# A change to a kernel

A Trainium2 kernel in raw Bass. Each change is traced through the code before it is run; then its result is given, and at the end why.

## The reference

~~~python
import numpy as np
import jax
import jax.numpy as jnp
def _softmax(x, axis=-1):
    return jax.nn.softmax(x, axis=axis)
def _gelu(x):
    return jax.nn.gelu(x, approximate=True)
def _silu(x):
    return jax.nn.silu(x)
def _sigmoid(x):
    return jax.nn.sigmoid(x)
def _layernorm(x, axis=-1, eps=1e-05):
    m = jnp.mean(x, axis=axis, keepdims=True)
    v = jnp.var(x, axis=axis, keepdims=True)
    return (x - m) / jnp.sqrt(v + eps)
def _scatter_add(tgt, idx, src, axis=0):
    return tgt.at[idx].add(src)
def _segment_sum(src, seg, n):
    return jax.ops.segment_sum(src, seg, n)
kernel_name = 'mk_gnn_resnorm_d2_gnn_r32_9b8321'
def setup_inputs(seed: int=0):
    np.random.seed(seed)
    _w = jnp.asarray
    def _rec_inputs():
        import jax
        import jax.numpy as jnp
        _gk = jax.random.key(seed)
        x = -0.0003713 + 1 * jax.random.normal(jax.random.fold_in(_gk, 1), (3125, 128), jnp.float32)
        _s = jax.random.randint(jax.random.fold_in(_gk, 2), (50000,), 0, 3125, jnp.int32)
        _d = jax.random.randint(jax.random.fold_in(_gk, 3), (50000,), 0, 3125, jnp.int32)
        _loop = jnp.arange(3125, dtype=jnp.int32)
        src = jnp.concatenate([_s, _d, _loop])
        dst = jnp.concatenate([_d, _s, _loop])
        _o = jnp.argsort(dst, stable=True)
        src = src[_o]
        dst = dst[_o]
        edge_type_8 = jax.random.randint(jax.random.fold_in(_gk, 13), (103125,), 0, 8, jnp.int32)
        edge_weight = jax.random.uniform(jax.random.fold_in(_gk, 14), (103125,), jnp.float32, 0.0, 1)
        return (x, src, dst, edge_type_8, edge_weight)
    x, src, dst, edge_type_8, edge_weight = _rec_inputs()
    def _L0_gnn_setup():
        import jax, jax.numpy as jnp
        import numpy as np
        N = 3125
        E = 50000
        D = 128
        L = 3
        OUT = 128
        key = jax.random.key(seed)
        ks = jax.random.split(key, 6)
        x = jax.random.normal(ks[0], (N, D), dtype=jnp.float32)
        edge_index = jax.random.randint(ks[1], (2, E), 0, N, dtype=jnp.int64)
        s = 1.0 / np.sqrt(D)
        conv_w = jax.random.normal(ks[2], (L, D, D), dtype=jnp.float32) * s
        conv_b = jax.random.normal(ks[3], (L, D), dtype=jnp.float32) * 0.01
        lin_w = jax.random.normal(ks[4], (OUT, D * (L + 1)), dtype=jnp.float32) * (1.0 / np.sqrt(D * (L + 1)))
        lin_b = jax.random.normal(ks[5], (OUT,), dtype=jnp.float32) * 0.01
        return {'x': x, 'edge_index': edge_index, 'conv_w': conv_w, 'conv_b': conv_b, 'lin_w': lin_w, 'lin_b': lin_b}
    _L0_gnn_all = _L0_gnn_setup()
    _L0_gnn_in = {k: v for k, v in _L0_gnn_all.items() if k in ('conv_w', 'conv_b', 'lin_w', 'lin_b')}
    del _L0_gnn_all
    def _L1_gnn_setup():
        import jax, jax.numpy as jnp
        import numpy as np
        N_NODES = 50000
        N_EDGES = 25000
        N_RELS = 8
        N_BASES = 4
        IN_FEAT = 128
        OUT_FEAT = 128
        key = jax.random.key(seed)
        k = jax.random.split(key, 7)
        x = jax.random.normal(k[0], (N_NODES, IN_FEAT), dtype=jnp.float32)
        edge_norm = jax.random.uniform(k[1], (N_EDGES,), dtype=jnp.float32)
        bases = jax.random.normal(k[2], (N_BASES, IN_FEAT, OUT_FEAT), dtype=jnp.float32) * 0.05
        w_comp = jax.random.normal(k[3], (N_RELS, N_BASES), dtype=jnp.float32)
        edge_src = jax.random.randint(k[4], (N_EDGES,), 0, N_NODES, dtype=jnp.int32)
        edge_dst = jax.random.randint(k[5], (N_EDGES,), 0, N_NODES, dtype=jnp.int32)
        edge_type = jax.random.randint(k[6], (N_EDGES,), 0, N_RELS, dtype=jnp.int32)
        return {'x': x, 'edge_norm': edge_norm, 'bases': bases, 'w_comp': w_comp, 'edge_src': edge_src, 'edge_dst': edge_dst, 'edge_type': edge_type}
    _L1_gnn_all = _L1_gnn_setup()
    _L1_gnn_in = {k: v for k, v in _L1_gnn_all.items() if k in ('bases', 'w_comp')}
    del _L1_gnn_all
    return {'x': x, 'src': src, 'dst': dst, 'edge_type_8': edge_type_8, 'edge_weight': edge_weight, 'L0_gnn_conv_w': _L0_gnn_in['conv_w'], 'L0_gnn_conv_b': _L0_gnn_in['conv_b'], 'L0_gnn_lin_w': _L0_gnn_in['lin_w'], 'L0_gnn_lin_b': _L0_gnn_in['lin_b'], 'L1_gnn_bases': _L1_gnn_in['bases'], 'L1_gnn_w_comp': _L1_gnn_in['w_comp']}
def reference(x, src, dst, edge_type_8, edge_weight, L0_gnn_conv_w, L0_gnn_conv_b, L0_gnn_lin_w, L0_gnn_lin_b, L1_gnn_bases, L1_gnn_w_comp):
    import jax
    import jax.numpy as jnp
    def _L0_gnn_ref(x, edge_index, conv_w, conv_b, lin_w, lin_b):
        import jax, jax.numpy as jnp
        import numpy as np
        N = 3125
        E = 50000
        D = 128
        L = 3
        OUT = 128
        n = x.shape[0]
        loop = jnp.arange(n, dtype=edge_index.dtype)
        src = jnp.concatenate([edge_index[0], loop])
        dst = jnp.concatenate([edge_index[1], loop])
        deg = jax.ops.segment_sum(jnp.ones_like(src, dtype=x.dtype), dst, num_segments=n)
        dinv = jnp.where(deg > 0, jax.lax.rsqrt(deg), 0.0)
        norm = (dinv[src] * dinv[dst])[:, None]
        def gcn_conv(h, W, b):
            hw = h @ W.T
            msg = hw[src] * norm
            agg = jax.ops.segment_sum(msg, dst, num_segments=n)
            return agg + b
        h_list = [x]
        for l in range(conv_w.shape[0]):
            h = jax.nn.elu(gcn_conv(h_list[l], conv_w[l], conv_b[l]))
            h = h + h_list[l]
            h_list.append(h)
        node_repr = jnp.concatenate(h_list, axis=1)
        return node_repr @ lin_w.T + lin_b
    def _L1_gnn_ref(x, edge_norm, bases, w_comp, edge_src, edge_dst, edge_type):
        import jax, jax.numpy as jnp
        import numpy as np
        N_NODES = 50000
        N_EDGES = 25000
        N_RELS = 8
        N_BASES = 4
        IN_FEAT = 128
        OUT_FEAT = 128
        N = x.shape[0]
        R = w_comp.shape[0]
        W = jnp.einsum('rb,bio->rio', w_comp, bases)
        msg = x[edge_src] * edge_norm[:, None]
        seg = edge_type * N + edge_dst
        agg = jax.ops.segment_sum(msg, seg, num_segments=R * N)
        agg = agg.reshape(R, N, -1)
        out = jnp.einsum('rni,rio->no', agg, W)
        return out
    edge_index = jnp.stack([src, dst])
    x = _layernorm(x + _L0_gnn_ref(x, edge_index, L0_gnn_conv_w, L0_gnn_conv_b, L0_gnn_lin_w, L0_gnn_lin_b), axis=-1)
    x = _layernorm(x + _L1_gnn_ref(x, edge_weight, L1_gnn_bases, L1_gnn_w_comp, src, dst, edge_type_8), axis=-1)
    return x
_drawn_inputs = setup_inputs
def setup_inputs(seed=0):
    import zlib
    import numpy as np
    out = dict(_drawn_inputs(seed))
    spreads = {}
    factors = {'L0_gnn_conv_b': 3.571, 'L0_gnn_lin_b': 3.657}
    for name, (base, spread) in spreads.items():
        noise = np.random.default_rng([zlib.crc32(name.encode()), seed]).standard_normal(out[name].shape)
        drawn = base * np.exp(spread * noise) if base else spread * noise
        out[name] = jnp.asarray(drawn.astype(out[name].dtype))
    for name, factor in factors.items():
        out[name] = (out[name] * factor).astype(out[name].dtype)
    return out
~~~

## The kernel

This version passes the check below. Parts that the changes do not touch are left out, as marked.

~~~python
import concourse.bass as bass
from concourse import mybir
from contextlib import ExitStack
def build_program(nc, x, src, dst, etype, eweight, conv_w, conv_b, lin_w, lin_b, bases, w_comp, out):
    fp32, bf16 = mybir.dt.float32, mybir.dt.bfloat16
    i32, u32 = mybir.dt.int32, mybir.dt.uint32
    ALU = mybir.AluOpType
    ACT = mybir.ActivationFunctionType
    AX = mybir.AxisListType
    ds = bass.ds
    P = 128
    N, D = x.shape
    E = src.shape[0]
    LAYERS = conv_w.shape[0]
    RELS, NB = w_comp.shape
    BLK = 125
    NBLK = N // BLK
    ROWL = E // BLK
    TILES = -(-E // P)
    TPB = 33
    BT = 3
    TB = TPB // BT
    AHEAD = 4
    GB = [0, 12, 24, TPB]
    DN = 64
    DH = 16
    SN = N - DN * DH
    NCHK = -(-SN // P)
    LNODES = SN - P * (NCHK - 1)
    LTILES = -(-(LNODES * TPB) // P) + 6
    TS = TPB * (NCHK - 1) + LTILES
    PAIRS = DH * DN // 2
    DC = TS + TS % 2
    EC = DC + PAIRS
    QD = 8
    CODES = 2 * NBLK
    PG = PAIRS // P
    assert NCHK == DH + 1 and DN == 8 * QD and PAIRS == P * PG
    PADN = 4095
    assert N == NBLK * BLK and E == ROWL * BLK and 0 < LNODES <= P
    BW = 5
    QW = BW * NBLK
    WIN = 256
    WUSE = WIN - 1
    UB = 5
    NBUK = UB * P
    SSTEP = 165
    NSMP = E // SSTEP // BLK
    GRP = 4
    GN = GRP * BW
    NGRP = -(-(N // BW) // GRP)
    CH = 480
    GPC = CH // GN
    NCH = -(-N // CH)
    LASTG = NGRP - GPC * (NCH - 1)
    CW = [CH] * (NCH - 1) + [N - CH * (NCH - 1)]
    SW = [CH] * (NCH - 1) + [LASTG * GN]
    COFF = [CH * NBLK * c for c in range(NCH)]
    ADJ = COFF[-1] + NBLK * SW[-1]
    UBT = 4
    NUB = -(-NBLK // UBT)
    WN = 48
    WBACK = 21
    LO = [P * j // TPB - WBACK for j in range(TPB)]
    MAGIC = 12582912.0
    EPS = 1e-5
    BIG = 6 * P
    TAILR = TILES - BIG
    LEFT = E - (TILES - 1) * P
    ctx = ExitStack()
    with ctx:
        def sb(name, shape, dt):
            return ctx.enter_context(nc.sbuf_tensor(name, shape, dt))
        def sem(name):
            return ctx.enter_context(nc.semaphore(name))
        ps = ctx.enter_context(nc.psum_tensor("ps", [P, 8, 512], fp32))
# ... lines 77 to 97 left out
        def carve(byte, cols, dt, size):
            return arena[:, byte // 2:(byte + cols * size) // 2].bitcast(dt)
# ... lines 100 to 105 left out
        EW = UB * WIN
# ... lines 107 to 112 left out
        RAW = 7 * P
# ... lines 114 to 124 left out
        SLOTS = 4
# ... lines 126 to 136 left out
        OHC = 2 * P * GRP * 2
# ... lines 138 to 142 left out
        RB = CH * NBLK * 2
# ... lines 144 to 158 left out
        coef = carve(2 * RB + 12544, NB * EC, fp32, 4).rearrange("p (b t) -> p b t", b=NB)
        sD = [carve(at, DN * NB * NBLK, fp32, 4).rearrange("p (m n) -> p m n", n=DN) for at in (23104, 78144)]
        xb = carve(103744, NBLK * D, fp32, 4).rearrange("p (s d) -> p s d", s=NBLK)
        acc = carve(116544, NB * P, fp32, 4)
        carry = carve(118592, NB * P, fp32, 4)
        aggf = carve(120640, NB * P, fp32, 4).rearrange("p (b n) -> p b n", b=NB)
        aggD = carve(122688, NB * DN, fp32, 4).rearrange("p (b n) -> p b n", b=NB)
        bnst = carve(123712, UBT * 8, fp32, 4).rearrange("p (t s) -> p t s", t=UBT)
        mv = carve(123840, NBLK * 2, fp32, 4).rearrange("p (t s) -> p t s", s=2)
        rstd = carve(124064, NBLK, fp32, 4)
# ... lines 169 to 176 left out
        gat = carve(127360, TPB * D, fp32, 4).rearrange("p (j d) -> p j d", j=TPB)
        zeros = arena[:, 144256 // 2:144256 // 2 + 512]
# ... lines 179 to 181 left out
        MS = 4
        mov = hT[:, 0:MS * BT * NB * WN].rearrange("p (s i b w) -> p s i b w", s=MS, i=BT, b=NB)
# ... lines 184 to 204 left out
        table_d = nc.dram_tensor("table_scratch", [N, D], fp32, kind="Internal").ap()
        dinv_d = nc.dram_tensor("dinv_scratch", [NBUK * BW], fp32, kind="Internal").ap()
        start_d = nc.dram_tensor("start_scratch", [NBUK * BW], fp32, kind="Internal").ap()
        edge_d = [nc.dram_tensor(f"edge_scratch{a}", [P, TILES], dt, kind="Internal").ap()
                  for a, dt in enumerate((fp32, u32, fp32, fp32, fp32))]
        h_d = [nc.dram_tensor(f"h_scratch{l}", [P, N], fp32, kind="Internal").ap() for l in range(LAYERS)]
        x1_d = nc.dram_tensor("x1_scratch", [N, D], fp32, kind="Internal").ap()
# ... lines 212 to 259 left out
        s_x1r = sem("x1_rows_loaded")
# ... lines 261 to 275 left out
        s_se = sem("quad_copied")
# ... lines 277 to 287 left out
        s_mu = sem("tiles_done")
        s_zero = sem("zeros_made")
        s_fold = sem("chunk_folded")
        s_af = sem("chunk_sum_ready")
        s_fin = sem("chunk_transformed")
        s_fv = sem("chunk_variance")
        s_fs = sem("chunk_std")
# ... lines 295 to 325 left out
        NJ = 2 + 8 + NCH + 6
        def cover(j):
            need = min(N, (j + 1) * UBT * BLK)
            return -(-need // CH)
        def blocks_of(j):
            return range(UBT * j, min(NBLK, UBT * (j + 1)))
        def agg_bank(l, c):
            return c % 3 if l == 0 else c % 5
        block = ctx.enter_context(nc.Block())
        GC = UBT * BLK
        GW = [min(N, GC * (c + 1)) - GC * c for c in range(NUB)]
        PASSES = 1 + LAYERS + NB
        def general_sp(sp):
            sp.wait_ge(s_x1d, 16 * NUB)
            sp.wait_ge(s_zero, 4)
            sp.dma_start(hT[:, :], h_d[0]).then_inc(e_ld, 16)
            for t, a in ((g_dst, 4), (g_src, 1), (g_w, 3), (g_ty, 2)):
# ... lines 343 to 372 left out
        def general_act(act):
            act.wait_ge(e_mm, TILES + 1)
            for c in range(NUB):
                ins = nc.scalar.activation(dinv_all[:, GC * c:GC * c + GW[c]], ps[:, c, 0:GW[c]], ACT.Sqrt, bias=onesf[:, 0:1])
                ins.then_inc(e_sq, 1)
            for l in range(LAYERS):
                for c in range(NUB):
                    act.wait_ge(e_min, NUB * l + c + 1)
                    nc.scalar.activation(work[:, 1, 0:GW[c]], work[:, 1, 0:GW[c]], ACT.Exp).then_inc(e_exp, 1)
            for r in range(2):
                act.wait_ge(e_var, r + 1)
                nc.scalar.activation(g_std[0:BLK, 0:NBLK], g_mv[0:BLK, :, 1], ACT.Sqrt, bias=epst[0:BLK, 0:1]).then_inc(e_std, 1)
        def general_dve(dve, link):
            V = nc.vector
# ... lines 387 to 396 left out
            def onehots(p):
                with dve.Fori(0, TILES) as t:
                    dve.wait_ge(e_mm, t + ((TILES + 1) * p + 1))
                    if p > 0:
                        V.tensor_copy(g_idx1[:, 0:1], g_src[:, ds(t, 1)]).then_inc(e_idx, 1)
                    if p <= LAYERS:
                        V.tensor_scalar(g_hot[:, :], g_iota[:, :], g_dst[:, ds(t, 1)], None, ALU.is_equal).then_inc(e_hot, 1)
                    else:
                        co = g_coef[:, ds(t, 1), p - 1 - LAYERS]
                        V.tensor_scalar(g_hot[:, :], g_iota[:, :], g_dst[:, ds(t, 1)], co, ALU.is_equal, ALU.mult).then_inc(e_hot, 1)
                dve.wait_ge(e_mm, (TILES + 1) * (p + 1))
# ... lines 408 to 433 left out
            def take(n, j, into):
                b0, nb = blocks_of(j)[0], len(blocks_of(j))
                dve.wait_ge(e_lin, NUB * n + j + 1)
                o = into[0:BLK, b0:b0 + nb, :]
                V.tensor_tensor(o, ps[0:BLK, 7, 0:nb * D].rearrange("p (s d) -> p s d", d=D), o, ALU.add).then_inc(e_lc, 1)
            def norm(r, v):
                for s in range(NBLK):
                    link(V.bn_stats(g_bn[0:BLK, 0:6], v[0:BLK, s, :]))
                    ins = V.bn_aggr(g_mv[0:BLK, s, :], g_bn[0:BLK, 0:6])
                    ins.then_inc(e_var, 1) if s == NBLK - 1 else link(ins)
                dve.wait_ge(e_std, r + 1)
                link(V.reciprocal(g_std[0:BLK, 0:NBLK], g_std[0:BLK, 0:NBLK]))
                for s in range(NBLK):
                    ins = V.tensor_scalar(v[0:BLK, s, :], v[0:BLK, s, :], g_mv[0:BLK, s, 0:1], g_std[0:BLK, s:s + 1], ALU.subtract, ALU.mult)
                    ins.then_inc((e_x1, e_y)[r], 1) if s == NBLK - 1 else link(ins)
# ... lines 449 to 464 left out
        def general_pe(pe):
            T = nc.tensor
            pe.wait_ge(e_io, 3)
            pe.wait_ge(e_ld, 16 * 8)
            def tiles(p):
                with pe.Fori(0, TILES) as t:
                    if p > 0:
                        pe.wait_ge(e_ga[p - 1], t * 16 + 16)
                    pe.wait_ge(e_hot, t + (TILES * p + 1))
                    for c in range(NUB):
                        last = T.matmul(ps[:, c, 0:GW[c]], g_rows[:, :], g_hot[:, GC * c:GC * c + GW[c]],
                                        start=False, stop=False, skip_group_check=True)
                    last.then_inc(e_mm, 1)
            def clear():
                for c in range(NUB):
                    last = T.matmul(ps[:, c, 0:GW[c]], g_zero[:, :], g_iota[:, 0:GW[c]],
                                    start=True, stop=False, skip_group_check=True)
                last.then_inc(e_mm, 1)
# ... lines 483 to 521 left out
        def _(sp):
# ... lines 523 to 574 left out
            FULL = P * (NCHK - 1)
# ... lines 576 to 600 left out
        def _(pool):
            for a in range(4):
                nc.gpsimd.memset(raws[a][:, 6, :], PADN if a == 0 else 0).then_inc(s_pad, 1)
            nc.gpsimd.iota(thr[:, :], pattern=[[BW, NBUK]], base=0, channel_multiplier=0, allow_small_or_imprecise_dtypes=True).then_inc(s_iota, 1)
            nc.gpsimd.iota(thr_g[:, :], pattern=[[BW * P, UB]], base=0, channel_multiplier=BW, allow_small_or_imprecise_dtypes=True).then_inc(s_iota, 1)
            nc.gpsimd.iota(iota_f[:, :], pattern=[[1, P]], base=0, channel_multiplier=-1, allow_small_or_imprecise_dtypes=True).then_inc(s_iota, 1)
            nc.gpsimd.iota(iota_v[:, :, :], pattern=[[1, P], [0, 2]], base=0, channel_multiplier=0, allow_small_or_imprecise_dtypes=True).then_inc(s_iota, 1)
            nc.gpsimd.iota(baseT[:, :], pattern=[[P, TILES]], base=0, channel_multiplier=0, allow_small_or_imprecise_dtypes=True).then_inc(s_iota, 1)
            nc.gpsimd.memset(ones[:, :], 1.0).then_inc(s_const, 1)
            nc.gpsimd.memset(onesf[:, :], 1.0).then_inc(s_const, 1)
# ... lines 611 to 637 left out
            nc.gpsimd.iota(nodeD[:, :].rearrange("p (h q) -> p h q", h=DH), pattern=[[DN, DH], [2, DN // 2]],
                           base=SN, channel_multiplier=0, allow_small_or_imprecise_dtypes=True).then_inc(s_nid, 1)
            pool.wait_ge(s_wpos, 1)
            pool.wait_ge(s_agg, NCH + 1)
# ... lines 642 to 648 left out
                nc.gpsimd.tensor_copy(rawDf[a][:, :, :], rawD[a][:, :, :]).then_inc(s_wflt, 1)
            pool.wait_ge(s_agg, NCH * (LAYERS - 1) + 5)
            nc.gpsimd.iota(iota_w[:, :], pattern=[[1, CODES]], base=0, channel_multiplier=0, allow_small_or_imprecise_dtypes=True).then_inc(s_zero, 1)
            nc.gpsimd.memset(carry[:, :], 0.0).then_inc(s_zero, 1)
            pool.wait_ge(s_agg, NCH * (LAYERS - 1) + 6)
            nc.gpsimd.iota(iota_l[:, :], pattern=[[1, BLK]], base=0, channel_multiplier=0, allow_small_or_imprecise_dtypes=True).then_inc(s_zero, 1)
            nc.gpsimd.memset(zeros[:, :], 0.0).then_inc(s_zero, 1)
            pool.wait_ge(s_flag, 1)
            covered = pool.value_load(flag[0:1, 0:1], min_val=0, max_val=1)
            with pool.If(covered == 1):
                def gathers(c, first, count=TPB):
                    for g in range(sum(1 for a in GB if a < count)):
                        pool.wait_ge(s_idx, 3 * c + g + 1)
                        pool.wait_ge(s_x1d, 16 * NUB)
                        for j in range(GB[g], min(count, GB[g + 1])):
                            q = j // BT
                            if j % BT == 0:
                                if not first or q:
                                    pool.wait_ge(s_pch, c * TB + q)
                                if not first or q > AHEAD:
                                    pool.wait_ge(s_mu, c * TB + (q - AHEAD))
                                nc.gpsimd.tensor_tensor(fst[:, 12:13], epst[:, 0:1], epst[:, 0:1], ALU.add).then_inc(s_pch, 1)
                            nc.gpsimd.indirect_dma_start(out=gat[:, j, :], out_offset=None, in_=x1_d,
                                                         in_offset=bass.IndirectOffsetOnAxis(ap=idxg[:, j:j + 1], axis=0)).then_inc(s_g[j // BT], 16)
                gathers(0, True)
                with pool.Fori(1, NCHK - 1) as c:
# ... lines 675 to 679 left out
        def _(act):
# ... lines 681 to 685 left out
            def take(dest, rows, cols):
                nonlocal n
                act.wait_ge(s_job, n + 1)
                nc.scalar.copy(dest, ps[0:rows, n % 7, 0:cols]).then_inc(s_ev, 1)
                n += 1
# ... lines 691 to 716 left out
            def write_block(c, i, slot):
                region = adj[:, COFF[c]:COFF[c] + NBLK * SW[c]].rearrange("p (s n) -> p s n", s=NBLK)
                k = GPC * c + 2 * i + slot
                act.wait_ge(s_blk, k + 1)
                at = i * (2 * GN) + slot * GN
                nc.scalar.copy(region[:, :, at:at + GN], ps[:, 3 + k % SLOTS, 0:GN * NBLK].rearrange("p (n s) -> p s n", s=NBLK), saturate=False).then_inc(s_ach, 1)
                counts = ps[:, 3 + k % SLOTS, 0:GN * NBLK]
                nc.scalar.activation(above[k % SLOTS], counts, ACT.Relu, bias=minus7[:, 0:1], accum_out=over[:, k:k + 1]).then_inc(s_adj, 1)
            def parts(l, t):
                if t < NUB:
                    b0, nb = blocks_of(t)[0], len(blocks_of(t))
                    act.wait_ge(s_uf, NUB * l + t + 1)
                    nc.scalar.copy(u[0:BLK, b0:b0 + nb, 0, :], work[0:BLK, t % 3, 0:nb * D].rearrange("p (s d) -> p s d", d=D)).then_inc(s_hi, 1)
                if 0 < t <= NUB:
                    b0, nb = blocks_of(t - 1)[0], len(blocks_of(t - 1))
                    act.wait_ge(s_r1, NUB * l + t)
                    nc.scalar.copy(u[0:BLK, b0:b0 + nb, 1, :], work[0:BLK, (t - 1) % 3, 0:nb * D].rearrange("p (s d) -> p s d", d=D)).then_inc(s_mid, 1)
            def exps(l, c):
                act.wait_ge(s_rd, 2 * NCH * l + 2 * c + 2)
                nc.scalar.activation(work[:, 1, 0:CW[c]], work[:, 1, 0:CW[c]], ACT.Exp).then_inc(s_exp, 1)
# ... lines 737 to 761 left out
            for j in range(NUB + 1):
# ... lines 763 to 766 left out
                if j > 0:
                    b0, nb = blocks_of(j - 1)[0], len(blocks_of(j - 1))
                    act.wait_ge(s_shift, j)
                    for q in range(b0, b0 + nb):
                        ins = nc.scalar.activation(xb[0:BLK, q, :], xb[0:BLK, q, :], ACT.Identity, bias=shift[0:BLK, q:q + 1], scale=rstd[0:BLK, q:q + 1])
                        ins.then_inc(s_x1, 1) if q == b0 + nb - 1 else ins.then_inc(s_ach, 1)
            act.wait_ge(s_flag, 1)
            covered = act.value_load(flag[0:1, 0:1], min_val=0, max_val=1)
            with act.If(covered == 1):
                act.wait_ge(s_zero, 4)
                nc.scalar.copy(ps[:, 4, 0:CODES], iota_w[:, :]).then_inc(s_iw, 1)
                def onehots(c, k):
                    for i in range(4):
                        ins = nc.scalar.activation(hotD[:, k % 2, i, :], iota_l[:, :], ACT.Abs, bias=nloD[:, ds(c * (4 * QD) + (4 * k + i), 1)])
                        if i == 3:
                            ins.then_inc(s_abs, 1)
                        else:
                            ins.then_inc(s_ach, 1)
                    act.wait_ge(s_abs, c * QD + (k + 1))
                    hq = hotD[:, k % 2, :, :].rearrange("p i v -> p (i v)")
                    nc.scalar.activation(hq, hq, ACT.Relu, bias=onesf[:, 0:1], scale=-1.0).then_inc(s_ho, 1)
                def evict(c, k, half):
                    for w in range(2):
                        act.wait_ge(s_sb, c * (2 * QD) + (2 * k + w + 1))
                        at = 8 * k + 4 * w
                        o = sD[half][0:BLK, :, at:at + 4].rearrange("p m (n t) -> p m n t", t=2)
                        nc.scalar.copy(o, ps[0:BLK, 6 + w, 0:2 * NB * CODES].rearrange("p (n m t) -> p m n t", n=2, t=2)).then_inc(s_se, 1)
                def root(c):
                    act.wait_ge(s_fv, c + 1)
                    nc.scalar.activation(fst[:, 8:9], fst[:, 7:8], ACT.Sqrt, bias=epst[:, 0:1]).then_inc(s_fs, 1)
                def root_dense(h):
                    act.wait_ge(s_dv, h + 1)
                    nc.scalar.activation(fstD[0:DN, 8:9], fstD[0:DN, 7:8], ACT.Sqrt, bias=epst[0:DN, 0:1]).then_inc(s_dsq, 1)
                def copy_dense(h):
                    act.wait_ge(s_dp, h + 1)
                    nc.scalar.copy(aggD[:, :, :].rearrange("p b n -> p (b n)"), ps[:, 5, 0:NB * DN]).then_inc(s_da, 1)
                def chunk(c, rank, half, following=True):
                    for k in range(QD):
                        if k == 0 and rank >= 2:
                            act.wait_ge(s_dp, c - 1)
                        evict(c, k, half)
                        if k < QD - 2:
                            onehots(c, k + 2)
                        elif following:
                            onehots(c + 1, k + 2 - QD)
                        if k == 0 and rank >= 2:
                            root_dense(c - 2)
                        if k == 4 and rank >= 1:
                            root(c - 1)
                        if k == 6 and rank >= 1:
                            copy_dense(c - 1)
                onehots(0, 0)
                onehots(0, 1)
# ... lines 820 to 834 left out
        def _(dve):
            chain = [0]
            def link(ins):
                chain[0] = chain[0] + 1
                ins.then_inc(s_vch, 1)
                dve.wait_ge(s_vch, chain[0])
            def rolled(lo, hi, links, body):
                start = chain[0]
                with dve.Fori(lo, hi) as i:
                    chain[0] = (i - lo) * links + start
                    body(i)
                chain[0] = start + links * (hi - lo)
            V = nc.vector
# ... lines 848 to 908 left out
            def onehots(k, pair, first, groups=2):
                if not first:
                    dve.wait_ge(s_blk, k - (SLOTS - 2))
                for a in range(2):
                    w = (P, QW)[a]
                    codes = sT[a][:, ds(k * 8, 8 * groups)].rearrange("p (j t) -> p j t", t=2)
                    V.tensor_tensor(hot[pair][a][:, 0:GRP * groups, 0:w, :], iota_v[:, None, 0:w, :].broadcast_to([P, GRP * groups, w, 2]),
                                    codes[:, :, None, :].broadcast_to([P, GRP * groups, w, 2]), ALU.is_equal).then_inc(s_hot, 1)
            def scaled(l, t):
                b0, nb = blocks_of(t)[0], len(blocks_of(t))
                dve.wait_ge(s_w, NUB * l + t + 1)
                if t >= 3:
                    dve.wait_ge(s_u, NUB * l + t - 2)
                bank = BANK0[t] if l == 0 else 5 + t % 3
                wk = work[0:BLK, t % 3, 0:nb * D].rearrange("p (s d) -> p s d", d=D)
                V.tensor_tensor(wk, ps[0:BLK, bank, 0:nb * D].rearrange("p (s d) -> p s d", d=D),
                                dinv_col[0:BLK, b0:b0 + nb, None].broadcast_to([BLK, nb, D]), ALU.mult).then_inc(s_uf, 1)
# ... lines 926 to 1022 left out
            L = LAYERS - 1
# ... lines 1024 to 1042 left out
            for t in range(NUB + 1):
                if t < NUB:
# ... lines 1045 to 1050 left out
                    for q in range(nb):
                        ins = V.bn_aggr(mv[0:BLK, b0 + q, :], bnst[0:BLK, q, 0:6])
                        ins.then_inc(s_var, 1) if q == nb - 1 else link(ins)
                    dve.wait_ge(s_var, t + 1)
                if t > 0:
# ... lines 1056 to 1065 left out
            with dve.If(covered == 1):
                def indices(c, g, count=TPB):
                    a, w = GB[g], min(count, GB[g + 1]) - GB[g]
                    if w > 0:
                        V.tensor_copy(idxg[:, a:a + w], srcI[:, ds(c * TPB + a, w)]).then_inc(s_idx, 1)
                for g in range(3):
                    indices(0, g)
                dve.wait_ge(s_iw, 1)
                def moving(c, q, head, n=BT):
                    if q >= MS:
                        dve.wait_ge(s_mu, c * TB + (q - MS + 1))
                    elif not head and q < TB % MS:
                        dve.wait_ge(s_mu, c * TB - (TB % MS - 1 - q))
                    for i in range(n):
                        ins = V.scalar_tensor_tensor(mov[:, q % MS, i, :, :], ps[:, 4:5, 0:WN].broadcast_to([P, NB, WN]),
                                                     dl[:, ds(c * TPB + (BT * q + i), 1)],
                                                     coef[:, :, ds(c * TPB + (BT * q + i), 1)].broadcast_to([P, NB, WN]),
                                                     ALU.is_equal, ALU.mult)
                        if i == n - 1:
                            ins.then_inc(s_m, 1)
                def quad(c, k, head):
                    if not head or k >= 2:
                        dve.wait_ge(s_sb, c * (2 * QD) + (2 * k - 2))
                    for i in range(4):
                        ins = V.scalar_tensor_tensor(movD[:, k % 2, i, :, :], ps[:, 4:5, 0:CODES].broadcast_to([P, NB, CODES]),
                                                     hiD[:, ds(c * (4 * QD) + (4 * k + i), 1)],
                                                     coef[:, :, ds(c * (4 * QD) + (DC + 4 * k + i), 1)].broadcast_to([P, NB, CODES]),
                                                     ALU.is_equal, ALU.mult)
                        if i == 3:
                            ins.then_inc(s_md, 1)
                def fold(c, batches=TB):
                    dve.wait_ge(s_mu, c * TB + batches)
                    link(V.tensor_tensor(acc[:, :], ps[:, 0, 0:NB * P], carry[:, :], ALU.add))
                    V.tensor_copy(carry[:, :], ps[:, 1, 0:NB * P]).then_inc(s_fold, 1)
                    dve.wait_ge(s_fold, c + 1)
                def stats(c):
                    dve.wait_ge(s_fin, c + 1)
                    yv = ystage[:, 1, :]
                    link(V.tensor_tensor(yv, ps[:, 3, 0:D], x1r[:, ds(c, 1), :].rearrange("p s d -> p (s d)"), ALU.add))
                    link(V.bn_stats(fst[:, 0:6], yv))
                    V.memset(fst[:, 10:11], 0.0)
                    V.bn_aggr(fst[:, 6:8], fst[:, 0:6]).then_inc(s_fv, 1)
                def stats_dense(h):
                    dve.wait_ge(s_df, h + 1)
                    yv = ystageD[0:DN, 1, :]
                    link(V.tensor_tensor(yv, ps[0:DN, 3, 0:D], x1rD[0:DN, ds(h, 1), :].rearrange("p s d -> p (s d)"), ALU.add))
                    link(V.bn_stats(fstD[0:DN, 0:6], yv))
                    V.memset(fstD[0:DN, 10:11], 0.0)
                    V.bn_aggr(fstD[0:DN, 6:8], fstD[0:DN, 0:6]).then_inc(s_dv, 1)
                def norm_dense(h, first):
                    dve.wait_ge(s_dsq, h + 1)
                    link(V.reciprocal(fstD[0:DN, 9:10], fstD[0:DN, 8:9]))
                    if not first:
                        dve.wait_ge(s_dout, h * 16)
                    V.tensor_scalar(ystageD[0:DN, 0, :], ystageD[0:DN, 1, :], fstD[0:DN, 6:7], fstD[0:DN, 9:10], ALU.subtract, ALU.mult).then_inc(s_dy, 1)
                    dve.wait_ge(s_dy, h + 1)
                def norm(c, first):
                    dve.wait_ge(s_fs, c + 1)
                    link(V.reciprocal(fst[:, 9:10], fst[:, 8:9]))
                    if not first:
                        dve.wait_ge(s_out, c * 16)
                    V.tensor_scalar(ystage[:, 0, :], ystage[:, 1, :], fst[:, 6:7], fst[:, 9:10], ALU.subtract, ALU.mult).then_inc(s_y, 1)
                    dve.wait_ge(s_y, c + 1)
                def chunk(c, rank, count=TPB, following=TPB):
                    at_stats, at_norm = (7, 9) if count == TPB else (6, 6)
                    for q in range(-(-count // BT)):
                        if q == 0 and count == TPB:
                            quad(c, 0, rank == 0)
                        moving(c, q, rank == 0, min(BT, count - BT * q))
                        if q == 0 and rank >= 1:
                            indices(c, 1, count)
                            fold(c - 1)
                            indices(c, 2, count)
                        if count == TPB:
                            for k in range(1, QD):
                                if (4 * k - 1) // BT == q:
                                    quad(c, k, rank == 0)
                        if q == 2 and rank >= 2:
                            stats_dense(c - 2)
                        if q == 3 and rank >= 1:
                            dve.wait_ge(s_mu, c * TB + 2)
                            V.tensor_tensor(aggf[:, :, :].rearrange("p b n -> p (b n)"), ps[:, 2, 0:NB * P], acc[:, :], ALU.add).then_inc(s_af, 1)
                        if q == 5 and rank >= 2:
                            norm_dense(c - 2, rank == 2)
                        if q == at_stats and rank >= 1:
                            if rank == 1:
                                dve.wait_ge(s_x1r, 48)
                            stats(c - 1)
                        if q == at_norm and rank >= 1:
                            norm(c - 1, rank == 1)
                        if q == 7:
                            indices(c + 1, 0, following)
                chunk(0, 0)
                chunk(1, 1)
                chunk(2, 2)
                rolled(3, NCHK - 2, 7, lambda c: chunk(c, 3))
                chunk(NCHK - 2, 3, following=LTILES)
                chunk(NCHK - 1, 3, count=LTILES, following=0)
                fold(NCHK - 1, -(-LTILES // BT))
                V.tensor_copy(aggf[:, :, :].rearrange("p b n -> p (b n)"), acc[:, :]).then_inc(s_af, 1)
                stats_dense(DH - 1)
                norm_dense(DH - 1, False)
                stats(NCHK - 1)
# ... lines 1169 to 1173 left out
        def _(pe):
            T = nc.tensor
# ... lines 1176 to 1182 left out
            def job(parts):
                nonlocal n
                if n >= 7:
                    pe.wait_ge(s_ev, n - 6)
                for o0, o1, src_ap, rows in parts:
                    last = T.transpose(ps[0:src_ap.shape[1], n % 7, o0:o1], src_ap, ident[0:rows, 0:rows])
                last.then_inc(s_job, 1)
                n += 1
# ... lines 1191 to 1212 left out
            def products(l, j):
                bank = BANK0[j] if l == 0 else 5 + j % 3
                for q, s in enumerate(blocks_of(j)):
                    last = T.matmul(ps[0:BLK, bank, D * q:D * (q + 1)], hT[:, BLK * s:BLK * (s + 1)],
                                    wT[:, l, :], start=True, stop=True)
                last.then_inc(s_w, 1)
# ... lines 1219 to 1232 left out
            def one_row(l, c, s, k, first=False, end=False):
                region = adj[0:BLK, COFF[c]:COFF[c] + NBLK * SW[c]].rearrange("p (s n) -> p s n", s=NBLK)
                return T.matmul(ps[:, agg_bank(l, c), 0:CW[c]], u[0:BLK, s, k, :], region[:, s, 0:CW[c]],
                                start=(first and s == 0 and k == 0), stop=(end and k == 2))
            def rows(l, c, s, first=False, end=False):
                for k in range(3):
                    last = one_row(l, c, s, k, first, end)
                return last
            def own_loops(l, c):
                lo, end = CH * c, CH * c + CW[c]
                while lo < end:
                    s = lo // BLK
                    hi = min(end, BLK * (s + 1))
                    for k in range(3):
                        T.matmul(ps[:, agg_bank(l, c), lo - CH * c:hi - CH * c], u[0:BLK, s, k, :], identb[0:BLK, lo - BLK * s:hi - BLK * s],
                                 start=False, stop=False)
                    lo = hi
# ... lines 1250 to 1282 left out
            for l in range(1, LAYERS):
# ... lines 1284 to 1296 left out
                for c in range(NCH):
# ... lines 1298 to 1301 left out
                    if l == LAYERS - 1 and c == 3:
                        pe.wait_ge(s_tot, 3)
                        pe.wait_ge(s_dl, 1)
                        T.matmul(ps[0:1, 7, 0:3], onesf[:, 0:1], totals[:, 0:3], start=True, stop=True).then_inc(s_totp, 1)
                    for s in range(NBLK - 1):
                        if c == 0 and s % UBT == 0:
# ... lines 1308 to 1311 left out
                    own_loops(l, c)
                    rows(l, c, NBLK - 1, end=True).then_inc(s_agg, 1)
            pe.wait_ge(s_flag, 1)
            pe.wait_ge(s_rel, LAYERS - 1)
# ... lines 1316 to 1329 left out
            with pe.If(covered == 1):
                pe.wait_ge(s_zero, 4)
                pe.wait_ge(s_x1, NUB)
                def tile(c, j, count):
                    q = j // BT
                    if j % BT == 0:
                        pe.wait_ge(s_g[q], c * (16 * BT) + 16 * min(BT, count - j))
                        pe.wait_ge(s_m, c * TB + (q + 1))
                    cuts = [(2, LO[j], min(0, LO[j] + WN)), (0, max(0, LO[j]), min(P, LO[j] + WN)), (1, max(P, LO[j]), LO[j] + WN)]
                    off = {0: 0, 1: -P, 2: P}
                    for bank, a, b in cuts:
                        if a >= b:
                            continue
                        o = ps[:, bank, 0:NB * P].rearrange("p (b n) -> p b n", b=NB)[:, :, a + off[bank]:b + off[bank]]
                        last = T.matmul(o, gat[:, j, :], mov[:, q % MS, j % BT, :, a - LO[j]:b - LO[j]], start=False, stop=False, skip_group_check=True)
                    if j % BT == BT - 1 or j == count - 1:
                        last.then_inc(s_mu, 1)
                def half_quad(c, d, head):
                    k, w = d // 2, d % 2
                    if w == 0:
                        pe.wait_ge(s_ho, c * QD + (k + 1))
                        pe.wait_ge(s_md, c * QD + (k + 1))
                    if not head or d >= 2:
                        pe.wait_ge(s_se, c * (2 * QD) + (d - 1))
                    for i in (2 * w, 2 * w + 1):
                        at = NB * CODES * (i % 2)
                        last = T.matmul(ps[0:BLK, 6 + w, at:at + NB * CODES], hotD[:, k % 2, i, :],
                                        movD[:, k % 2, i, :, :].rearrange("p b v -> p (b v)"), start=True, stop=True)
                    last.then_inc(s_sb, 1)
                def dense(s, half):
                    last = T.matmul(ps[:, 5, 0:NB * DN].rearrange("p (b n) -> p b n", b=NB), xb[0:BLK, s, :],
                                    sD[half][0:BLK].rearrange("p (b v) n -> p b v n", b=NB)[:, :, s, :], start=(s == 0), stop=(s == NBLK - 1))
                    if s == NBLK - 1:
                        last.then_inc(s_dp, 1)
                def finish(c, rank):
                    pe.wait_ge(s_af, c + 1)
                    if rank >= 2:
                        pe.wait_ge(s_dv, c)
                    for b in range(NB):
                        last = T.matmul(ps[:, 3, 0:D], aggf[:, b, :], basesS[:, b, :], start=(b == 0), stop=(b == NB - 1))
                    last.then_inc(s_fin, 1)
                def finish_dense(h):
                    pe.wait_ge(s_da, h + 1)
                    pe.wait_ge(s_fv, h + 1)
                    for b in range(NB):
                        last = T.matmul(ps[0:DN, 3, 0:D], aggD[:, b, :], basesS[:, b, :], start=(b == 0), stop=(b == NB - 1))
                    last.then_inc(s_df, 1)
                def chunk(c, rank, half, count=TPB):
                    full = count == TPB
                    if full:
                        half_quad(c, 0, rank == 0)
                    if rank >= 1:
                        pe.wait_ge(s_se, c * (2 * QD))
                        for s in range(3):
                            dense(s, 1 - half)
                        pe.wait_ge(s_fold, c)
                    for bank in (2, 0, 1):
                        n = NB * P if rank == 0 else 2
                        T.matmul(ps[:, bank, 0:n], zeros[:, 0:P], zeros[:, 0:n], start=True, stop=False, skip_group_check=True)
                    for j in range(count):
                        tile(c, j, count)
                        if rank >= 1:
                            for s in ((j + 3,) if full else (2 * j + 3, 2 * j + 4)):
                                if s < NBLK:
                                    dense(s, 1 - half)
                        if full and j % 2 == 1 and j < 4 * QD - 1:
                            half_quad(c, (j + 1) // 2, rank == 0)
                        if j == 14 and rank >= 1:
                            finish(c - 1, rank)
                    if rank >= 1:
                        finish_dense(c - 1)
                chunk(0, 0, 0)
# ... lines 1402 to 1409 left out
_INS = ['x', 'src', 'dst', 'edge_type_8', 'edge_weight', 'L0_gnn_conv_w', 'L0_gnn_conv_b', 'L0_gnn_lin_w',
        'L0_gnn_lin_b', 'L1_gnn_bases', 'L1_gnn_w_comp']
_OUTS = [((3125, 128), 'float32')]
def kernel(**inputs):
# ... lines 1414 to 1419 left out
    for name in _INS:
        a = _np.ascontiguousarray(inputs[name])
        arrays[f"in_{name}_dram"] = a
        args.append(nc.dram_tensor(f"in_{name}_dram", a.shape, _mybir.dt.from_np(a.dtype), kind="ExternalInput").ap())
    for i, (shape, dtype) in enumerate(_OUTS):
        dt = _mybir.dt.from_np(_np.dtype(dtype))
        args.append(nc.dram_tensor(f"out_{i}_dram", shape, dt, kind="ExternalOutput").ap())
# ... lines 1427 to 1431 left out
~~~

## The check

Each version is built for the chip and then run in the instruction-level simulator with its race detector on. The run must end, and the outputs must be finite and agree with the reference within bounds. A version can fail by a data race, a semaphore race, a deadlock, NaN or inf, wrong values, a read of memory that it has not written, or a refusal by the build. The simulator fills memory that was never written with NaN and refuses most reads of bytes that still belong to an earlier tile. The race detector takes semaphore waits and drains, with what follows from them, as order. Queue order serves between TensorE's matmuls and transposes, except in the row-tile case below; on another engine it does not order a compute instruction's write after an earlier compute instruction's read, whatever the distance. It also counts as data races, when nothing orders them, two engines on one PSUM bank and 32-partition quadrant, reads included; two matmuls from different row tiles of one tiling mode into one bank and quadrant; and two Pool instructions in which different Q7 cores both read or both write the same 16 partitions, the cores being counted from each operand's start partition. A wait on an engine's compute instruction covers its earlier compute instructions. Most reads of SBUF or PSUM bytes last written under another tensor's name are refused, padding included.

## Change 1, to the kernel above

~~~diff
--- before.py
+++ after.py
@@ -62,6 +62,11 @@
     WN = 48
     WBACK = 21
     LO = [P * j // TPB - WBACK for j in range(TPB)]
+    AT = WBACK
+    ABOVE = P - WBACK
+    SPLIT = (P * BT) * 7 // TPB - WBACK
+    HB = 7
+    SPILL = LO[TPB - 1] + WN - P
     MAGIC = 12582912.0
     EPS = 1e-5
     BIG = 6 * P
@@ -159,9 +164,9 @@
         coef = carve(2 * RB + 12544, NB * EC, fp32, 4).rearrange("p (b t) -> p b t", b=NB)
         sD = [carve(at, DN * NB * NBLK, fp32, 4).rearrange("p (m n) -> p m n", n=DN) for at in (23104, 78144)]
         xb = carve(103744, NBLK * D, fp32, 4).rearrange("p (s d) -> p s d", s=NBLK)
-        acc = carve(116544, NB * P, fp32, 4)
-        carry = carve(118592, NB * P, fp32, 4)
+        carry = carve(118592, NB * P, fp32, 4).rearrange("p (b n) -> p b n", b=NB)
         aggf = carve(120640, NB * P, fp32, 4).rearrange("p (b n) -> p b n", b=NB)
+        accN = [ps[:, k, 0:NB * P].rearrange("p (b n) -> p b n", b=NB) for k in range(3)]
         aggD = carve(122688, NB * DN, fp32, 4).rearrange("p (b n) -> p b n", b=NB)
         bnst = carve(123712, UBT * 8, fp32, 4).rearrange("p (t s) -> p t s", t=UBT)
         mv = carve(123840, NBLK * 2, fp32, 4).rearrange("p (t s) -> p t s", s=2)
@@ -288,6 +293,7 @@
         s_mu = sem("tiles_done")
         s_zero = sem("zeros_made")
         s_fold = sem("chunk_folded")
+        s_low = sem("lower_places_taken")
         s_af = sem("chunk_sum_ready")
         s_fin = sem("chunk_transformed")
         s_fv = sem("chunk_variance")
@@ -649,7 +655,7 @@
                 nc.gpsimd.tensor_copy(rawDf[a][:, :, :], rawD[a][:, :, :]).then_inc(s_wflt, 1)
             pool.wait_ge(s_agg, NCH * (LAYERS - 1) + 5)
             nc.gpsimd.iota(iota_w[:, :], pattern=[[1, CODES]], base=0, channel_multiplier=0, allow_small_or_imprecise_dtypes=True).then_inc(s_zero, 1)
-            nc.gpsimd.memset(carry[:, :], 0.0).then_inc(s_zero, 1)
+            nc.gpsimd.memset(carry[:, :, :], 0.0).then_inc(s_zero, 1)
             pool.wait_ge(s_agg, NCH * (LAYERS - 1) + 6)
             nc.gpsimd.iota(iota_l[:, :], pattern=[[1, BLK]], base=0, channel_multiplier=0, allow_small_or_imprecise_dtypes=True).then_inc(s_zero, 1)
             nc.gpsimd.memset(zeros[:, :], 0.0).then_inc(s_zero, 1)
@@ -811,9 +817,8 @@
                             onehots(c + 1, k + 2 - QD)
                         if k == 0 and rank >= 2:
                             root_dense(c - 2)
-                        if k == 4 and rank >= 1:
+                        if k == 6 and rank >= 1:
                             root(c - 1)
-                        if k == 6 and rank >= 1:
                             copy_dense(c - 1)
                 onehots(0, 0)
                 onehots(0, 1)
@@ -1093,11 +1098,18 @@
                                                      ALU.is_equal, ALU.mult)
                         if i == 3:
                             ins.then_inc(s_md, 1)
-                def fold(c, batches=TB):
+                def lower(c):
+                    V.memset(aggf[:, :, ABOVE:P], 0.0)
+                    V.tensor_tensor(aggf[:, :, 0:ABOVE], accN[0][:, :, AT:P], carry[:, :, 0:ABOVE], ALU.add).then_inc(s_low, 1)
+                    dve.wait_ge(s_low, c + 1)
+                def upper(c):
+                    dve.wait_ge(s_mu, c * TB + TB)
+                    link(V.tensor_tensor(aggf[:, :, SPLIT:P], accN[1][:, :, 0:P - SPLIT], aggf[:, :, SPLIT:P], ALU.add))
+                    V.tensor_copy(carry[:, :, 0:SPILL], accN[1][:, :, P - SPLIT:P - SPLIT + SPILL]).then_inc(s_fold, 1)
+                    dve.wait_ge(s_fold, c + 1)
+                def ahead_of(c, batches):
                     dve.wait_ge(s_mu, c * TB + batches)
-                    link(V.tensor_tensor(acc[:, :], ps[:, 0, 0:NB * P], carry[:, :], ALU.add))
-                    V.tensor_copy(carry[:, :], ps[:, 1, 0:NB * P]).then_inc(s_fold, 1)
-                    dve.wait_ge(s_fold, c + 1)
+                    V.tensor_tensor(aggf[:, :, ABOVE:P], accN[0][:, :, 0:AT], aggf[:, :, ABOVE:P], ALU.add).then_inc(s_af, 1)
                 def stats(c):
                     dve.wait_ge(s_fin, c + 1)
                     yv = ystage[:, 1, :]
@@ -1127,42 +1139,47 @@
                     V.tensor_scalar(ystage[:, 0, :], ystage[:, 1, :], fst[:, 6:7], fst[:, 9:10], ALU.subtract, ALU.mult).then_inc(s_y, 1)
                     dve.wait_ge(s_y, c + 1)
                 def chunk(c, rank, count=TPB, following=TPB):
-                    at_stats, at_norm = (7, 9) if count == TPB else (6, 6)
+                    full = count == TPB
                     for q in range(-(-count // BT)):
-                        if q == 0 and count == TPB:
+                        if q == 0 and full:
                             quad(c, 0, rank == 0)
                         moving(c, q, rank == 0, min(BT, count - BT * q))
                         if q == 0 and rank >= 1:
                             indices(c, 1, count)
-                            fold(c - 1)
+                            upper(c - 1)
                             indices(c, 2, count)
-                        if count == TPB:
+                        if full:
                             for k in range(1, QD):
                                 if (4 * k - 1) // BT == q:
                                     quad(c, k, rank == 0)
                         if q == 2 and rank >= 2:
                             stats_dense(c - 2)
-                        if q == 3 and rank >= 1:
-                            dve.wait_ge(s_mu, c * TB + 2)
-                            V.tensor_tensor(aggf[:, :, :].rearrange("p b n -> p (b n)"), ps[:, 2, 0:NB * P], acc[:, :], ALU.add).then_inc(s_af, 1)
+                        if q == (8 if full else 3) and rank >= 1:
+                            ahead_of(c, HB if full else 2)
                         if q == 5 and rank >= 2:
                             norm_dense(c - 2, rank == 2)
-                        if q == at_stats and rank >= 1:
-                            if rank == 1:
-                                dve.wait_ge(s_x1r, 48)
-                            stats(c - 1)
-                        if q == at_norm and rank >= 1:
-                            norm(c - 1, rank == 1)
                         if q == 7:
                             indices(c + 1, 0, following)
+                        if q == (9 if full else 6):
+                            if rank >= 1:
+                                if rank == 1:
+                                    dve.wait_ge(s_x1r, 48)
+                                stats(c - 1)
+                            if full:
+                                if rank == 0:
+                                    dve.wait_ge(s_mu, c * TB + HB)
+                                lower(c)
+                        if q == (10 if full else 6) and rank >= 1:
+                            norm(c - 1, rank == 1)
                 chunk(0, 0)
                 chunk(1, 1)
                 chunk(2, 2)
                 rolled(3, NCHK - 2, 7, lambda c: chunk(c, 3))
                 chunk(NCHK - 2, 3, following=LTILES)
                 chunk(NCHK - 1, 3, count=LTILES, following=0)
-                fold(NCHK - 1, -(-LTILES // BT))
-                V.tensor_copy(aggf[:, :, :].rearrange("p b n -> p (b n)"), acc[:, :]).then_inc(s_af, 1)
+                lower(NCHK - 1)
+                dve.wait_ge(s_mu, (NCHK - 1) * TB + -(-LTILES // BT))
+                V.tensor_tensor(aggf[:, :, 0:ABOVE], accN[2][:, :, 0:ABOVE], aggf[:, :, 0:ABOVE], ALU.add).then_inc(s_af, 1)
                 stats_dense(DH - 1)
                 norm_dense(DH - 1, False)
                 stats(NCHK - 1)
@@ -1335,13 +1352,13 @@
                     if j % BT == 0:
                         pe.wait_ge(s_g[q], c * (16 * BT) + 16 * min(BT, count - j))
                         pe.wait_ge(s_m, c * TB + (q + 1))
-                    cuts = [(2, LO[j], min(0, LO[j] + WN)), (0, max(0, LO[j]), min(P, LO[j] + WN)), (1, max(P, LO[j]), LO[j] + WN)]
-                    off = {0: 0, 1: -P, 2: P}
-                    for bank, a, b in cuts:
-                        if a >= b:
-                            continue
-                        o = ps[:, bank, 0:NB * P].rearrange("p (b n) -> p b n", b=NB)[:, :, a + off[bank]:b + off[bank]]
-                        last = T.matmul(o, gat[:, j, :], mov[:, q % MS, j % BT, :, a - LO[j]:b - LO[j]], start=False, stop=False, skip_group_check=True)
+                    if j < (HB * BT if count == TPB else 2 * BT):
+                        bank, a = 0, LO[j] + AT
+                    elif count == TPB:
+                        bank, a = 1, LO[j] - SPLIT
+                    else:
+                        bank, a = 2, LO[j]
+                    last = T.matmul(accN[bank][:, :, a:a + WN], gat[:, j, :], mov[:, q % MS, j % BT, :, :], start=False, stop=False, skip_group_check=True)
                     if j % BT == BT - 1 or j == count - 1:
                         last.then_inc(s_mu, 1)
                 def half_quad(c, d, head):
@@ -1378,24 +1395,30 @@
                     full = count == TPB
                     if full:
                         half_quad(c, 0, rank == 0)
-                    if rank >= 1:
-                        pe.wait_ge(s_se, c * (2 * QD))
-                        for s in range(3):
-                            dense(s, 1 - half)
-                        pe.wait_ge(s_fold, c)
-                    for bank in (2, 0, 1):
+                    def opened(bank):
                         n = NB * P if rank == 0 else 2
                         T.matmul(ps[:, bank, 0:n], zeros[:, 0:P], zeros[:, 0:n], start=True, stop=False, skip_group_check=True)
+                    if rank >= 1:
+                        pe.wait_ge(s_low, c)
+                    opened(0)
+                    if rank == 0:
+                        opened(2)
                     for j in range(count):
+                        if full and j == HB * BT:
+                            if rank >= 1:
+                                pe.wait_ge(s_fold, c)
+                            opened(1)
                         tile(c, j, count)
                         if rank >= 1:
-                            for s in ((j + 3,) if full else (2 * j + 3, 2 * j + 4)):
-                                if s < NBLK:
+                            if j == 1:
+                                pe.wait_ge(s_se, c * (2 * QD))
+                            for s in ((j - 1,) if full else (2 * j - 2, 2 * j - 1)):
+                                if 0 <= s < NBLK:
                                     dense(s, 1 - half)
+                            if j == (24 if full else 13):
+                                finish(c - 1, rank)
                         if full and j % 2 == 1 and j < 4 * QD - 1:
                             half_quad(c, (j + 1) // 2, rank == 0)
-                        if j == 14 and rank >= 1:
-                            finish(c - 1, rank)
                     if rank >= 1:
                         finish_dense(c - 1)
                 chunk(0, 0, 0)
~~~

### Trace

1. The diff, hunk by hunk.
- Constants: `AT`=21, `ABOVE`=107, `SPLIT`=2688//33-21=60, `HB`=7, `SPILL`=103+48-128=23.
- Buffers: `acc` goes, `carry` becomes 3-D, and `accN` views PSUM banks 0, 1, 2 as [NB][128].
- Semaphore `s_low` is new; the Pool memset of `carry` is reindexed.
- ACT: `root(c-1)` moves from k=4 to k=6, ahead of `copy_dense`.
- DVE: `fold` becomes `lower`, `upper`, `ahead_of`; `stats` and `norm` move to q=9 and q=10.
- DVE tail: `lower(16)`, then an add from bank 2.
- PE `tile`: one matmul per tile, bank chosen by j.
- PE `chunk`: banks opened separately; `dense` starts at j=1; `finish` runs at j=24 or j=13.

2. Sizes: SN = 3125-1024 = 2101, NCHK = 17, LNODES = 53, LTILES = 14+6 = 20. The last chunk is c=16, with 20 tiles in 7 batches.

3. Do the windows fit in a full chunk? For j=0, a = LO[0]+21 = 0. For j=20, LO=56, so a=77 and the end is 125. For bank 1, j=21 gives a=0 and j=32 gives a=43, ending at 91. Bank 1 columns 0..67 are positions 60..127 and columns 68..90 are the spill of 23. `carry[:, :, 0:SPILL]` takes exactly these, and the Pool memset supplies zeros in 23..106. `ACT` waits `s_zero`>=4 before `s_iw`, which DVE waits for. The geometry closes for full chunks.

4. PSUM order on bank 0. `lower(c)` follows s_mu >= 11c+7, through `ahead_of(c, HB)` or the explicit wait when rank is 0. PE's next write is `opened(0)` of c+1, after `pe.wait_ge(s_low, c)` with c+1 in place of c. That wait also covers the earlier `ahead_of(c)`. The order closes.

5. Bank 1: `upper(c-1)` waits s_mu >= 11c and increments `s_fold`; PE runs `opened(1)` at j=21 after `pe.wait_ge(s_fold, c)`. Bank 2 is opened in chunk 0 and written again only in chunk 16. DVE reads it after s_mu >= 176+7, when PE is done with it.

6. `aggf` reuse. Could `lower(c)` overwrite it while `finish(c-1)` still reads? At q=9 `stats(c-1)` runs first and waits `s_fin` >= c, which is PE's last read. In `lower`, the memset covers 107..127 and the add 0..106, so they are disjoint, and `dve.wait_ge(s_low, c + 1)` covers both. In `upper` the add is linked. `ahead_of` then adds bank 0 columns 0..20 into 107..127 after that link. No race remains here.

7. Does the moved schedule deadlock? PE j=24 needs s_m at q=8, issued by DVE before `ahead_of`, which needs only 7 batches. `finish(c-1)` then gets `s_af`=c. `stats(c-1)` at q=9 follows quad 7, which waits s_sb >= 16c+12, reached at j=21. ACT's `evict` at k=6 needs half quads 12 and 13, issued at j=23 and j=25. Half quad 15 at j=29 needs s_se 16c+14, met by that evict before `root`. `copy_dense` needs dense(24), issued at j=25. DVE q=10 waits for `root`. In the last chunk dense(24) falls at 2j-2=24, j=13, just before `finish`. No cycle shows in the printed lines; ACT's last calls are left out.

8. `rolled(..., 7, ...)`: links per trip are upper 1, stats_dense 2, norm_dense 1, stats 2, norm 1, a total of 7. The chain count holds.

9. What does `opened` leave behind? `n = NB * P if rank == 0 else 2`: only chunk 0 writes zeros over the whole bank. For later chunks a two-column start matmul runs. The Trainium skill, on PSUM, says that such a matmul clears the written bits of the whole bank in the quadrants written but not the data; unwritten bytes stay readable with old values. So every column read whose sum reaches the output must be written in the same chunk or be zero for ever. In full chunks, bank 0 columns 0..124 are overwritten and 125..127 stay zero from chunk 0. Bank 1 columns 0..90 are all overwritten. Both are sound.

10. The same question for chunk 16. There `j < (HB * BT if count == TPB else 2 * BT)` sends only j=0..5 to bank 0. LO[5] = 640//33-21 = -2, so a=19 and the last column written is 66. Columns 67..124 hold chunk 15's sums, with their bits clear. Does rank 0 in the PE call save it? The PE calls after `chunk(0, 0, 0)` are left out. However, `finish(c - 1, rank)` and `finish_dense(c - 1)` run only at rank >= 1, and DVE's `stats(c-1)` in the last chunk waits for that `finish`; the rank is not 0. So n=2.

11. What reads those columns? `lower(NCHK - 1)` executes `V.tensor_tensor(aggf[:, :, 0:ABOVE], accN[0][:, :, AT:P], carry[:, :, 0:ABOVE], ALU.add)`, over columns 21..127. Column 67 is position 46, so positions 46..103 receive chunk 15's sums for its own positions 46..103. The later add from bank 2 (j=6..19, a = LO[6]=2 up to 52+48=100) brings the right sums but removes nothing. Bank 2 itself is zero where unwritten, by chunk 0's full zeroing.

12. Do those positions reach the output? Chunk 16 has 53 nodes, positions 0..52. Positions 46..52, seven nodes, carry a foreign node's aggregate of comparable size. `s_af` then leads to the final transform and `stats(NCHK-1)`. Layernorm acts per row, so seven rows come out finite but plainly wrong. Positions 53 and up belong to no node of the chunk. In the previous version bank 0 of this chunk was written for positions 0..99, so its stale part lay beyond node 52.

13. Would something fail earlier? The stale bytes were written by matmuls, so the read is of written memory, ordered by semaphores, finite, and under the name `ps`. New operands have at most one PSUM tensor input on VectorE, and each matmul writes 4*48=192 columns in one bank.

14. Forecast: order and waits hold, and the certain fault is the stale part of bank 0 in the short last chunk, giving wrong values in seven nodes' rows. The remaining doubt is how tight the bound is for so few rows.

Verdict before the run: it gives wrong values (chance of passing: 7 in 100).

### Result

The version gave wrong values.

~~~text
output 0 (3125, 128): relative error 3.927e-02 (under 2e-2 is asked for); farthest at (2096, 17): -0.43883398175239563 for 2.9797885417938232
~~~

## Trying a fix

Steps 10 to 12 found it: node 2096 is position 48 of chunk 16, inside the seven rows 2094..2100 named there, and 3.927e-02 fits so few bad rows. The repair must zero bank 0 whole before that short chunk; `opened` does so without changing any read.

~~~diff
--- before.py
+++ after.py
@@ -1397,5 +1397,5 @@
                         half_quad(c, 0, rank == 0)
                     def opened(bank):
-                        n = NB * P if rank == 0 else 2
+                        n = NB * P if rank == 0 or not full else 2
                         T.matmul(ps[:, bank, 0:n], zeros[:, 0:P], zeros[:, 0:n], start=True, stop=False, skip_group_check=True)
                     if rank >= 1:
~~~

In chunk 16 `opened(0)` now writes 512 zeros, so columns 67..127 are zero when `lower(NCHK - 1)` reads them, while the six tiles accumulate onto zeros. The wait on `s_low` already orders the wider write after the last reads of bank 0. Banks 1 and 2 are not opened there, `zeros` has 512 columns, and no count changes. The remaining risk is a second fault in the left-out calls, which seems small since only the values were reported. Chance of passing: 94 in 100.

The patched version passed the check.

The run confirms the repair in the simulator; the patched version was not run on a chip. It cures the fault and gives up no overlap: one matmul in the short chunk writes 512 columns in place of two. "must zero bank 0 whole" is too strong: columns 67..73 decide the rows. A narrower read of bank 0 in `lower(NCHK - 1)` would also do, if the rest of `aggf[:, :, 0:ABOVE]` were still written from `carry`; left alone it would keep chunk 15's sums. Step 12 names "Positions 46..52", not rows 2094..2100.

## Why change 1 failed

The rule that decides the case is the Trainium skill's, on PSUM: a start matmul clears the written bits of the bank in its quadrants but not the data, and columns it does not write stay readable. Before the change the same two-column opening was harmless, because the short chunk wrote bank 0 for positions 0..99, beyond node 52. A chip would be harmed too, since the skill page states this retention for trn2.

The trace in hindsight. Steps 9 to 12 decided it. Recounting SN = 2101, LTILES = 20, LO[5] = -2, LO[19] = 52, the link total of 7 and the half-quad trips gives the same values. The result settles step 14's doubt about the bound: 3.927e-02 exceeds 2e-2. Step 10 inferred a nonzero rank for the left-out PE calls from DVE's wait for `finish`; the repair fits, because `or not full` changes `n` only for a chunk with rank at least 1 that is not full. Step 7 leaves ACT's last calls open; the passing run of the patched version shows no deadlock there.

To carry over. When accumulation windows are moved between PSUM banks and a bank is opened by a narrow start matmul, compare, for the short last trip as well, the columns written in that trip with the columns read. The start matmul clears bits and leaves old data in columns not written.
